# Start-up path of the fused adaLN, gated-scan and MoE kernel: earlier PE warm-up, split modulation load and its semaphores, and deferred second-block variance on ScalarE

A Trainium2 kernel in raw Bass, reviewed for correctness before it was run.

## The reference

~~~python
import numpy as np
import jax
import jax.numpy as jnp
def _softmax(x, axis=-1):
    return jax.nn.softmax(x, axis=axis)
def _gelu(x):
    return jax.nn.gelu(x, approximate=True)
def _silu(x):
    return jax.nn.silu(x)
def _sigmoid(x):
    return jax.nn.sigmoid(x)
def _layernorm(x, axis=-1, eps=1e-05):
    m = jnp.mean(x, axis=axis, keepdims=True)
    v = jnp.var(x, axis=axis, keepdims=True)
    return (x - m) / jnp.sqrt(v + eps)
def _scatter_add(tgt, idx, src, axis=0):
    return tgt.at[idx].add(src)
def _segment_sum(src, seg, n):
    return jax.ops.segment_sum(src, seg, n)
kernel_name = 'mk_adaln_d1_jaxref_r2_8eb56f'
def setup_inputs(seed: int=0):
    np.random.seed(seed)
    _w = jnp.asarray
    def _L0_attn_setup():
        import jax, jax.numpy as jnp
        import numpy as np
        DIM = 512
        EPS = 1e-12
        def _rmsnorm(x, gamma):
            norm = jnp.sqrt(jnp.sum(x * x, axis=-1, keepdims=True))
            scale = jnp.asarray(np.sqrt(x.shape[-1]), x.dtype)
            return x / jnp.maximum(norm, EPS) * scale * gamma
        key = jax.random.key(seed)
        k1, k2, k3 = jax.random.split(key, 3)
        b, n, d = (2, 2048, DIM)
        x = jax.random.normal(k1, (b, n, d), dtype=jnp.float32)
        w_qkva = jax.random.normal(k2, (3 * d, d), dtype=jnp.float32) * (1.0 / np.sqrt(d))
        gamma = jnp.ones((d,), dtype=jnp.float32)
        return {'x': x, 'gamma': gamma, 'w_qkva': w_qkva}
    _L0_attn_in = _L0_attn_setup()
    def _L0_ffn_setup():
        import jax, jax.numpy as jnp
        import numpy as np
        K = 2
        CAP_FACTOR = 1.25
        key = jax.random.key(seed)
        ks = jax.random.split(key, 6)
        B, T, C, H, E = (8, 1024, 512, 2048, 8)
        return {'x': jax.random.normal(ks[0], (B, T, C), dtype=jnp.float32), 'Wr': jax.random.normal(ks[1], (C, E), dtype=jnp.float32) * 0.02, 'W1': jax.random.normal(ks[2], (E, C, H), dtype=jnp.float32) * 0.02, 'b1': jax.random.normal(ks[3], (E, H), dtype=jnp.float32) * 0.02, 'W2': jax.random.normal(ks[4], (E, H, C), dtype=jnp.float32) * 0.02, 'b2': jax.random.normal(ks[5], (E, C), dtype=jnp.float32) * 0.02}
    _L0_ffn_in = _L0_ffn_setup()
    _L0_c = _w((lambda *s: np.random.randn(*s).astype(np.float32) * 0.05)(4, 512))
    _L0_wmod = _w((lambda *s: np.random.randn(*s).astype(np.float32) * 0.05)(512, 6 * 512) * 512 ** (-0.5))
    _d = {'L0_attn_x': _L0_attn_in['x'], 'L0_attn_gamma': _L0_attn_in['gamma'], 'L0_attn_w_qkva': _L0_attn_in['w_qkva'], 'L0_ffn_Wr': _L0_ffn_in['Wr'], 'L0_ffn_W1': _L0_ffn_in['W1'], 'L0_ffn_b1': _L0_ffn_in['b1'], 'L0_ffn_W2': _L0_ffn_in['W2'], 'L0_ffn_b2': _L0_ffn_in['b2'], 'L0_c': _L0_c, 'L0_wmod': _L0_wmod}
    _x0 = _d['L0_attn_x']
    _d['L0_attn_x'] = jax.random.normal(jax.random.fold_in(jax.random.key(seed), 1), (4, 2048, 512), dtype=_x0.dtype)
    del _x0
    return _d
def reference(L0_attn_x, L0_attn_gamma, L0_attn_w_qkva, L0_ffn_Wr, L0_ffn_W1, L0_ffn_b1, L0_ffn_W2, L0_ffn_b2, L0_c, L0_wmod):
    def _L0_attn_ref(x, gamma, w_qkva):
        import jax, jax.numpy as jnp
        import numpy as np
        DIM = 512
        EPS = 1e-12
        def _rmsnorm(x, gamma):
            norm = jnp.sqrt(jnp.sum(x * x, axis=-1, keepdims=True))
            scale = jnp.asarray(np.sqrt(x.shape[-1]), x.dtype)
            return x / jnp.maximum(norm, EPS) * scale * gamma
        d = x.shape[-1]
        xn = _rmsnorm(x, gamma)
        qkva = jnp.einsum('bnd,ed->bne', xn, w_qkva)
        q, kv, a = (qkva[..., :d], qkva[..., d:2 * d], qkva[..., 2 * d:])
        a = jax.nn.sigmoid(a)
        def binary_operator(e_i, e_j):
            a_i, kv_i = e_i
            a_j, kv_j = e_j
            return (a_j * a_i, a_j * kv_i + kv_j)
        _, kv_scan = jax.lax.associative_scan(binary_operator, (a, kv), axis=1)
        return q * kv_scan
    def _L0_ffn_ref(x, Wr, W1, b1, W2, b2):
        import jax, jax.numpy as jnp
        import numpy as np
        K = 2
        CAP_FACTOR = 1.25
        B, T, C = x.shape
        E = Wr.shape[1]
        capacity = int(T / E * CAP_FACTOR)
        probs = jax.nn.softmax(x @ Wr, axis=-1)
        topk_probs, topk_experts = jax.lax.top_k(probs, K)
        S = T * K
        e_flat = topk_experts.reshape(B, S)
        p_flat = topk_probs.reshape(B, S)
        x_rep = jnp.repeat(x, K, axis=1)
        onehot = jax.nn.one_hot(e_flat, E, dtype=jnp.int32)
        pos_all = jnp.cumsum(onehot, axis=1) - onehot
        pos = jnp.take_along_axis(pos_all, e_flat[..., None], axis=-1)[..., 0]
        keep = pos < capacity
        pos_c = jnp.minimum(pos, capacity - 1)
        b_idx = jnp.broadcast_to(jnp.arange(B)[:, None], (B, S))
        buf = jnp.zeros((E, B, capacity, C), dtype=x.dtype)
        buf = buf.at[e_flat, b_idx, pos_c].add(x_rep * keep[..., None].astype(x.dtype))
        h = jax.nn.relu(jnp.einsum('ebnc,ech->ebnh', buf, W1) + b1[:, None, None, :])
        y = jnp.einsum('ebnh,ehc->ebnc', h, W2) + b2[:, None, None, :]
        y_tok = y[e_flat, b_idx, pos_c]
        y_tok = y_tok * keep[..., None].astype(x.dtype) * p_flat[..., None]
        out = y_tok.reshape(B, T, K, C).sum(axis=2)
        return out
    x = L0_attn_x
    mod = (_silu(L0_c) @ L0_wmod).reshape(L0_c.shape[0], 6, 1, -1)
    sa, ca, ga, sb, cb, gb = (mod[:, 0], mod[:, 1], mod[:, 2], mod[:, 3], mod[:, 4], mod[:, 5])
    ga = (2 * (ga >= 0) - 1) * jnp.maximum(jnp.abs(ga), 0.25)
    gb = (2 * (gb >= 0) - 1) * jnp.maximum(jnp.abs(gb), 0.25)
    h = _layernorm(x, axis=-1) * (1 + ca) + sa
    x = x + ga * _L0_attn_ref(h, L0_attn_gamma, L0_attn_w_qkva)
    h = _layernorm(x, axis=-1) * (1 + cb) + sb
    x = x + gb * _L0_ffn_ref(h, L0_ffn_Wr, L0_ffn_W1, L0_ffn_b1, L0_ffn_W2, L0_ffn_b2)
    return x
_drawn_inputs = setup_inputs
def setup_inputs(seed=0):
    import zlib
    import numpy as np
    out = dict(_drawn_inputs(seed))
    spreads = {'L0_attn_gamma': (1.0, 0.2)}
    factors = {'L0_ffn_Wr': 4.154,
     'L0_ffn_W1': 4.39,
     'L0_ffn_b1': 8.0,
     'L0_ffn_W2': 3.63,
     'L0_ffn_b2': 26.619}
    for name, (base, spread) in spreads.items():
        noise = np.random.default_rng([zlib.crc32(name.encode()), seed]).standard_normal(out[name].shape)
        drawn = base * np.exp(spread * noise) if base else spread * noise
        out[name] = jnp.asarray(drawn.astype(out[name].dtype))
    for name, factor in factors.items():
        out[name] = (out[name] * factor).astype(out[name].dtype)
    return out
~~~

## The kernel before

This version passed the check below.

Parts that the change does not touch are left out, as marked.

~~~python
from contextlib import ExitStack
import concourse.bass as bass
from concourse import mybir
ALU = mybir.AluOpType
ACT = mybir.ActivationFunctionType
AX = mybir.AxisListType.X
F32 = mybir.dt.float32
F16 = mybir.dt.float16
I32 = mybir.dt.int32
ABSMAX = bass.bass_isa.ReduceOp.absmax
P = 128
B, T, D = 4, 2048, 512
TOKENS = B * T
KC = D // P
E = 8
H = 2048
HC = H // P
CAP = int(T / E * 1.25)
SLOTS = B * CAP
NSLOTS = E * SLOTS
BLK = 512
TB = BLK // P
NB = TOKENS // BLK
BPB = T // BLK
UNIT = 2 * CAP
UT = UNIT // P
ROW = 2 * D + 8
META = D
KEXP = 4
HID_SHIFT = 2.0 ** -9
B1_SHIFT = 2.0 ** -18
TINY = 2.0 ** -100
FAR = 1.0e6
MODW = 6 * D + 8
NCH = 14
NRT = 28
XSCALE = 16.0
BIG = 1.0e30
MOD_LINKS = 14
MOD_BANK = {0: 6, 1: 5, 2: 2, 3: 3, 4: 4, 5: 1}
ROW_DONE = {1: 1, 0: 2, 2: 3, 3: 4, 4: 5, 5: 6}
WQ_LINKS = 12
WLINKS = 20
W2_MAX = (14, 16, 18, 20)
W2_SCALE = 21
W2_HI = (24, 26, 28, 30)
W2_LO = (25, 27, 29, 31)
NP = HC // 2
PERIOD = 7
SLOT_P1, SLOT_P2, SLOT_P6, SLOT_P5, SLOT_P7, SLOT_P4, SLOT_P3 = 0, 3, 4, 6, 8, 12, 16
SLOT_R0, SLOT_R1, SLOT_H11, SLOT_R2, SLOT_H22, SLOT_Q21, SLOT_H21, SLOT_H12 = 1, 5, 5, 9, 11, 13, 14, 18
SLOT_C11, SLOT_L11, SLOT_C22, SLOT_L22, SLOT_L21, SLOT_C12, SLOT_L12 = 4, 6, 10, 12, 15, 17, 20
NSLOT = PERIOD * (NP - 1) + SLOT_L12 + 1
NLINK = 12
WARM = 48
PLAIN = 2
W2_NEXT = 6
EXPONENT = 0x7F800000
def build_program(nc, x, gamma, wq, wr, w1, b1, w2, b2, ct, wmod, out):
    xf = x.rearrange("b t d -> (b t) d")
    rows = nc.dram_tensor("slot_rows", [NSLOTS, ROW // 2], I32, kind="Internal").ap()
    mod_rows = nc.dram_tensor("mod_rows", [B, MODW], F32, kind="Internal").ap()
    with ExitStack() as ctx:
        def sb(name, shape, dt):
            return ctx.enter_context(nc.sbuf_tensor(name, shape, dt))
        def sem(name):
            return ctx.enter_context(nc.semaphore(name))
        def sems(name, n):
            return [sem(f"{name}{i}") for i in range(n)]
        reg_a = sb("reg_a", [P, 2 * KC * H], F16)
        reg_b = sb("reg_b", [P, 2 * HC * D], F16)
        reg_c = sb("reg_c", [P, 2 * HC * UNIT], F16)
        reg_d = sb("reg_d", [P, 4 * 2048], F32)
        reg_e = sb("reg_e", [P, 15392], F32)
        w1s = [reg_a[:, (1 - s) * KC * H:(2 - s) * KC * H].rearrange("p (c h) -> p c h", c=KC) for s in range(2)]
        w2s = reg_b[:, :].rearrange("p (s c d) -> p s c d", s=2, c=HC)
        hid = reg_c[:, :].rearrange("p (s c n) -> p s c n", s=2, c=HC)
        stage = reg_d[:, :].rearrange("p (q n) -> p q n", q=4)
        xbuf = reg_b[:, :].bitcast(F32).rearrange("p (s t d) -> p s t d", s=4, t=TB)
        wqs = reg_c[:, 0:8 * 3 * D].rearrange("p (s c e) -> p s c e", s=2, c=KC)
# ... lines 81 to 141 left out
        upper = sb("upper", [P, P], F16)
        ones = sb("ones", [P, P], F16)
        junk = sb("junk", [P, 3, BLK], mybir.dt.bfloat16)
        cts = sb("cts", [P, KC, B], F32)
        csig = sb("csig", [P, KC, B], F32)
        silc = sb("silc", [P, KC, B], F32)
# ... lines 148 to 204 left out
        sli = sb("sli", [P, 2, 2, TB], I32)
        idi = sb("idi", [P, TB], I32)
        idf = sb("idf", [P, TB], F32)
        ecur = sb("ecur", [P, 1], F32)
        meta = sb("meta", [P, 2, UT, 3], F32)
        midx = sb("midx", [P, 2, UT], I32)
        gt = sb("gt", [P, 3, UT], F32)
        b1r = sb("b1r", [P, HC], F32)
        b1s = sb("b1s", [P, B, HC], F32)
        wmx = sb("wmx", [P, 8], F32)
        wm = sb("wm", [P, 2, 11], F32)
        wmg = sb("wmg", [P, 2], F32)
        wex = sb("wex", [P, 2], F32)
        wsc = sb("wsc", [P, 2], F32)
        wis = sb("wis", [P, 2], F32)
        bank = [ctx.enter_context(nc.psum_tensor(f"bank{i}", [P, 512], F32)) for i in range(8)]
        bank_a, bank_kv, bank_q, bank_t, bank_r = bank[0], bank[1:3], bank[3:5], bank[5:7], bank[7]
        def turn_bank(n, t):
            return (bank[5], bank[6], bank[4], bank[7])[t] if n == NB - 1 else bank_t[t % 2]
        bank_h, bank_y = bank[0:4], [bank[4], bank[7]]
        bank_u, bank_p2, bank_v = bank[0:3], bank[6], [bank[3], bank[5]]
        s_const = sem("s_const")
        s_zrow = sem("s_zrow")
        s_cd = sem("s_cd")
        s_small = sem("s_small")
        s_wmod = sems("s_wmod", 6)
        s_wqraw = sems("s_wqraw", KC)
        s_wmax = sem("s_wmax")
        s_mod0 = sem("s_mod0")
        s_mrow1 = sem("s_mrow1")
        s_spread = sem("s_spread")
        s_pm = sem("s_pm")
        s_warm = sem("s_warm")
        s_pmt = sem("s_pmt")
        s_modc2 = sem("s_modc2")
        s_csig = sem("s_csig")
        s_silc = sem("s_silc")
        s_modmm = sem("s_modmm")
        s_dch = sem("s_dch")
        s_modw = sem("s_modw")
        s_max0 = sem("s_max0")
        s_maxt = sem("s_maxt")
        s_modc = sem("s_modc")
        s_wch0 = sem("s_wch0")
        s_gat = sem("s_gat")
        s_shb = sem("s_shb")
        s_wqhi = sem("s_wqhi")
        s_wqlo = sem("s_wqlo")
        s_init = sem("s_init")
        s_x = sems("s_xin", 4)
        s_ma = sem("s_ma")
        s_mb = sem("s_mb")
# ... lines 257 to 275 left out
        s_x2 = sem("s_x2")
        s_out = sems("s_out", 4)
        s_nm2 = sem("s_nm2")
        s_var2 = sem("s_var2")
# ... lines 280 to 289 left out
        s_pos = sem("s_pos")
        s_send = sems("s_send", 2)
        s_stg = sems("s_stg", 4)
        s_b1 = sem("s_b1")
        s_b2 = sem("s_b2")
# ... lines 295 to 300 left out
        s_inv = sem("s_inv")
        s_g = sems("s_g", 2)
        s_xt = sem("s_xt")
        s_meta = sem("s_meta")
# ... lines 305 to 308 left out
        s_hlo = sem("s_hlo")
        s_fill = sems("s_fill", 4)
        s_rel = sems("s_rel", 4)
        s_nch = sem("s_nch")
        s_ahi = sem("s_ahi")
# ... lines 314 to 344 left out
        s_yo = sem("s_yo")
        s_add = sems("s_add", 2)
        s_added = sem("s_added")
        s_passed = sem("s_passed")
# ... lines 349 to 363 left out
        def rt_at(q, j):
            return (BPB * NRT + 1) * q + NRT * j + NRT + 1
        def tok(ap, n):
            return ap[bass.ds(n * BLK, BLK), :].rearrange("(t p) d -> p t d", p=P)
        def fill_max(e, which):
            return 8 * (e - 1) + 2 * which
        def fill_w1(e):
            return 8 * (e - 1) + 4
        def fill_w2(e):
            return 8 * (e - 1) + 6
        def pairs_to(v):
            return NP * (v - PLAIN)
        rows16 = rows.bitcast(F16)
        def slot_cols(v):
            return rows16[bass.ds(v * UNIT, UNIT), 0:2 * D]
        def slot_meta(v):
            return rows[bass.ds(v * UNIT, UNIT), META:META + 4].rearrange("(t p) n -> p t n", p=P)
        @block.sync
        def _(sp):
            def load_x(q, j):
                sp.dma_start(xbuf[:, j, :, :], tok(xf, 4 * q + j)).then_inc(s_x[j], 16)
            def load_mod(q, k, s):
                src = mod_rows[bass.ds(q, 1), k * D:(k + 2) * D].to_broadcast([P, 2 * D])
                dst = mods[:, (0 if k == 0 else 2):(2 if k == 0 else 4), :].rearrange("p m d -> p (m d)")
                sp.dma_start(dst, src).then_inc(s, 16)
            sp.dma_start(cts[:, :, :], ct).then_inc(s_small, 16)
            sp.dma_start(gam[:, :], gamma).then_inc(s_small, 16)
            sp.dma_start(wrr[:, :, :], wr).then_inc(s_small, 16)
            wm = wmod.rearrange("(c p) n -> p c n", p=P)
            def load_wmod(m):
                dst = (stage[:, m, :] if m < 4 else wmod_hi[:, m - 4, :]).rearrange("p (c n) -> p c n", c=KC)
                sp.dma_start(dst, wm[:, :, m * D:(m + 1) * D]).then_inc(s_wmod[m], 16)
            def load_wq(c):
                sp.dma_start(wq_raw[:, c, :], wq[c * P:(c + 1) * P, :]).then_inc(s_wqraw[c], 16)
            load_wmod(1)
            load_x(0, 0)
            load_wmod(0)
            load_wq(0)
            load_wq(1)
            load_wmod(2)
            load_wq(2)
            load_wmod(3)
            load_wq(3)
            load_wmod(4)
            load_wmod(5)
            def fill(e, b):
                s0 = e * SLOTS + b * CAP
                z0 = b % 2 * (P // 2)
                half, whole = (s0, s0 + P // 2) if z0 else (s0 + 2 * P, s0)
                sp.dma_start(rows[whole:whole + 2 * P, :].rearrange("(t p) n -> p t n", p=P),
                             zrow[:, :].unsqueeze(1).to_broadcast([P, 2, ROW // 2])).then_inc(s_init, 16)
                sp.dma_start(rows[half:half + P // 2, :], zrow[z0:z0 + P // 2, :]).then_inc(s_init, 16)
            def turn_x(q, j):
                n = 4 * q + j
                wait_alone(sp, s_qkv, 12 * (n - 1))
                for t in range(TB):
                    wait_alone(sp, s_xlo, TB * n + t + 1)
                    sp.dma_start_transpose(xns[:, j % 2, :, :, t * P:(t + 1) * P].rearrange("p s c n -> p (s c) n"),
                                           xrow[:, t, :]).then_inc(s_xn, 16)
            def turn_h(q, j):
# ... lines 424 to 428 left out
            def step(q, j, i):
# ... lines 430 to 461 left out
                if i == 0:
                    for c in range(4):
                        sp.dma_start(stage[:, c, :], w1[0, c * P:(c + 1) * P, :]).then_inc(s_stg[c], 16)
                    sp.dma_start(b1r[:, :], b1[0, :, :]).then_inc(s_b1, 16)
                if has(i, -1):
# ... lines 467 to 480 left out
            def load_w2(e):
                for c in range(4):
                    wait(sp, s_wlo, 8 * e + c + 1)
                    sp.dma_start(stage[:, c, :].rearrange("p (c d) -> p c d", c=4),
                                 w2[e, c * 4 * P:(c + 1) * 4 * P, :]
                                 .rearrange("(c p) d -> p c d", p=P)).then_inc(s_stg[c], 16)
# ... lines 487 to 502 left out
            def bring_w2(e, n, f):
                for q in range(4):
                    c0 = 8 * f + 2 * q
                    bring(n + f, q, w2[e, c0 * P:(c0 + 2) * P, :].rearrange("(c p) d -> p c d", p=P))
            def next_unit(v):
                if v == PLAIN:
# ... lines 509 to 562 left out
        def _(pool):
# ... lines 564 to 615 left out
            def all_max(e, which):
# ... lines 617 to 619 left out
                else:
                    wait_alone(pool, s_nch, NLINK * (e - 1) + (8 if which else 3))
                    src = wm[:, which, 9:10]
                g.partition_all_reduce(wmg[:, which:which + 1], src, P, ABSMAX).then_inc(s_wall, 1)
            rstd1(0)
# ... lines 625 to 636 left out
            rstd2(NB - 1)
            g.partition_all_reduce(pmy[:, 1:2], pmy[:, 0:1], P, ABSMAX).then_inc(s_warm, 1)
            scatter(NB - 2)
            all_max(0, 1)
            scatter(NB - 1)
            for k in range(4):
                pool.wait_ge(s_out[k], 16 * BPB)
            for e in range(E):
                for u in range(2):
                    if e + 1 < E and u == 1:
                        all_max(e + 1, 1)
                    for t in range(UT):
                        if e + 1 < E and u == 0 and t == (2 if e else 3):
                            all_max(e + 1, 0)
                        i = UT * u + t
                        wait_alone(pool, s_yo, 2 * UT * e + i + 1)
                        g.indirect_dma_start(
                            out=out, out_offset=bass.IndirectOffsetOnAxis(ap=midx[:, u, t:t + 1], axis=0),
                            in_=yo[:, i % 2, :], in_offset=None, compute_op=ALU.add).then_inc(s_add[i % 2], 16)
                        wait(pool, s_add[i % 2], 16 * (UT * e + i // 2 + 1))
                        pool.sem_inc(s_added, 1)
        @block.scalar
        def _(act):
            a = nc.scalar
            act.sem_inc(s_hhi, 4)
            act.wait_ge(s_small, 48)
            a.activation(csig[:, :, :], cts[:, :, :], ACT.Sigmoid).then_inc(s_csig, 1)
            def stats1(q, j):
                n = 4 * q + j
                wait(act, s_x[j], 16 * (q + 1))
                for t in range(TB):
                    if t < 2:
                        wait(act, s_var1, TB * (n - 1) + t + 3)
                    else:
                        wait(act, s_sum1, TB * n + t - 1)
                    a.activation(junka[:, t % 2, :], xbuf[:, j, t, :], ACT.Copy,
                                 accum_out=sum1[:, t:t + 1]).then_inc(s_sum1, 1)
                wait(act, s_sum1, TB * n + TB)
                wait(act, s_a1, TB * n)
                a.activation(nm1[:, 0, :], sum1[:, :], ACT.Copy, scale=-1.0 / D).then_inc(s_nm1, 1)
                a.activation(nm1[:, 1, :], sum1[:, :], ACT.Copy, scale=-(float(D) ** -1.5)).then_inc(s_nm1, 1)
                wait(act, s_nm1, 2 * n + 2)
                wait(act, s_r1, n)
                for t in range(TB):
                    if t >= 2:
                        wait(act, s_var1, TB * n + t - 1)
                    a.activation(junka[:, t % 2, :], xbuf[:, j, t, :], ACT.Square, bias=nm1[:, 1, t:t + 1],
                                 scale=float(D) ** -0.5, accum_out=vs1[:, t:t + 1]).then_inc(s_var1, 1)
            def square(n):
                wait(act, s_rn, n)
                for t in range(TB):
                    wait(act, s_h1, TB * n + t + 1)
                    wait(act, s_sq, TB * n + t - 1)
                    dst = junka[:, 2, :] if t % 2 == 0 else junk[:, 0, :]
                    a.activation(dst, h1[:, t, :], ACT.Square, scale=float(D) ** -0.5 / XSCALE,
                                 accum_out=ss1[:, t:t + 1]).then_inc(s_sq, 1)
            def hi1(n):
                wait(act, s_xn, 16 * TB * n)
                wait(act, s_rn, n + 1)
                for t in range(TB):
                    a.activation(xrow[:, t, 0:D], h1[:, t, :], ACT.Copy, scale=rn1[:, t:t + 1]).then_inc(s_xhi, 1)
            def mean2(q, j):
                n = 4 * q + j
                wait(act, s_x2, TB * n + TB)
                wait(act, s_a2, TB * n)
                a.activation(nm2[:, 0, :], sum2[:, :], ACT.Copy, scale=-1.0 / D).then_inc(s_nm2, 1)
                a.activation(nm2[:, 1, :], sum2[:, :], ACT.Copy, scale=-(float(D) ** -1.5)).then_inc(s_nm2, 1)
# ... lines 704 to 721 left out
                    wait(act, s_ht, 16 * TB * (n - 1))
                for t in range(t0, t1):
                    wait(act, s_h2, TB * n + t + 1)
                    a.activation(row[:, n % 2, t, 0:D], h2[:, t, :], ACT.Copy).then_inc(s_rhi, 1)
            def sent(n):
                wait(act, s_send[n % 2], 2 * TB * 16 * (n // 2 + 1))
            stats1(0, 0)
            def mod_copy(m):
                act.wait_ge(s_modmm, ROW_DONE[m])
                if m == 5:
                    act.wait_ge(s_modc, 1)
                a.activation(modr[0:B, m * D:(m + 1) * D], bank[MOD_BANK[m]][0:B, :], ACT.Copy,
                             bias=1.0 if m == 4 else 0.0).then_inc(s_modc2, 1)
            mod_copy(0)
            act.wait_ge(s_spread, 2)
            a.activation(mods[:, 0, :], bank[0][:, :], ACT.Copy).then_inc(s_mod0, 1)
            square(0)
            hi1(0)
            act.wait_ge(s_wch0, WQ_LINKS - 4)
            for c in range(KC):
                act.wait_ge(s_wqraw[c], 16)
            for c in range(KC):
                a.activation(wqs[:, 0, c, :], wq_raw[:, c, :], ACT.Copy, scale=gsc[:, c:c + 1]).then_inc(s_wqhi, 1)
            for m in range(2, 6):
                mod_copy(m)
            stats1(0, 1)
            act.wait_ge(s_wch0, WQ_LINKS)
            def sigmoid(n, c):
                wait(act, s_qkv, 12 * n + 3 * c + 1)
                wait(act, s_scn, KC * n + c - 1)
                if n == NB - 1 and c == 0:
                    act.wait_ge(s_out[1], 16 * BPB)
                    act.wait_ge(s_a2, TB * (NB - 2))
                a.activation(sig_of(n)[:, c % 2, :], bank_a[:, :], ACT.Sigmoid, scale=iq[:, 0:1]).then_inc(s_sig, 1)
            def step(q, j, i):
                n = 4 * q + j
                if has(i, 0):
                    sigmoid(n, 0)
                if has(i, 1):
                    square(n + 1)
                if has(i, -1):
                    pq, pj = rel(q, j, -1)
                    mean2(pq, pj)
                if i == 0:
                    sigmoid(n, 1)
                if has(i, 1):
                    hi1(n + 1)
                if has(i, 0) and i > 0:
                    sigmoid(n, 1)
                if has(i, -2):
                    exps(n - 2)
                if has(i, -1):
                    var2(n - 1, 0, TB)
                if has(i, 0):
                    sigmoid(n, 2)
                    sigmoid(n, 3)
                if has(i, -1):
                    row_hi(n - 1, 0, TB)
                if has(i, 2):
                    stats1(*rel(q, j, 2))
                if 6 <= i <= 8:
                    w_hi_quarter(0, 0, i - 6)
                if i == 14:
                    w_hi_quarter(0, 0, 3)
            def w_hi_quarter(e, which, c):
# ... lines 787 to 790 left out
                else:
# ... lines 792 to 794 left out
                    d = w2s[:, 0, 4 * c:4 * c + 4, :].rearrange("p c d -> p (c d)")
                a.activation(d, stage[:, c, :], ACT.Copy, scale=wsc[:, which:which + 1]).then_inc(s_whi, 1)
            def w_hi(e, which):
                for c in range(4):
# ... lines 799 to 865 left out
            def w2_hi(e, k):
# ... lines 867 to 869 left out
                wait(act, s_mm2, 2 * UT * e + 1)
                c0 = 8 * f + 2 * q
                a.activation(w2s[:, 0, c0:c0 + 2, :], stage_q[:, q, :, :], ACT.Copy,
                             scale=wsc[:, 1:2]).then_inc(s_chi, 1)
            def w_cast(w, q, f, s):
# ... lines 875 to 899 left out
                        wait(act, s_tlo, v - PLAIN + 1)
                        for t in range(NSLOT):
                            for p in range(NP):
                                pair_step(v, p, t - PERIOD * p)
                            if u == 0 and t % PERIOD == 3 and t // PERIOD < 8:
                                w2_hi(e, t // PERIOD)
                    if u == 1 and e + 1 < E:
                        blocks_hi(e + 1, 0)
                        sums_hi(e + 1, 0)
                    if PLAIN <= v + 1 < 2 * E:
                        x_hi(v + 1)
                    if u == 1 and e + 1 < E:
                        blocks_hi(e + 1, 1)
                        sums_hi(e + 1, 1)
        @block.vector
        def _(dve):
            v_ = nc.vector
            links = [0]
            def link(ins):
                links[0] += 1
                ins.then_inc(s_dch, 1)
                dve.wait_ge(s_dch, links[0])
            dve.sem_inc(s_rt, NRT + 1)
            dve.sem_inc(s_hlo, 4)
            dve.sem_inc(s_yd, 2)
            for e in range(E):
                v_.memset(rev[:, :, e:e + 1], float(E - e)).then_inc(s_cd, 1)
                v_.memset(lim[:, e:e + 1], float(e * SLOTS + CAP)).then_inc(s_cd, 1)
                v_.memset(cm[:, e:e + 1], e * SLOTS / P).then_inc(s_cd, 1)
                v_.memset(cb[:, e:e + 1], e * SLOTS / P).then_inc(s_cd, 1)
            dve.wait_ge(s_csig, 1)
            dve.wait_ge(s_small, 48)
            v_.tensor_tensor(silc[:, :, :], csig[:, :, :], cts[:, :, :], ALU.mult).then_inc(s_silc, 1)
            v_.memset(ecur[:, :], 0.0).then_inc(s_cd, 1)
            v_.memset(ones32[:, :], 1.0).then_inc(s_cd, 1)
            v_.memset(ones[:, :], 1.0).then_inc(s_cd, 1)
            v_.memset(modr[0:B, 6 * D:MODW], 0.0).then_inc(s_cd, 1)
            dve.wait_ge(s_const, 3)
            v_.tensor_copy(idf[:, :], idi[:, :]).then_inc(s_cd, 1)
            def apply1(q, j, part):
                n = 4 * q + j
                if part == 0:
                    wait(dve, s_nm1, 2 * n + 1)
                    wait(dve, s_xlo, TB * n)
                    if j == 0:
                        wait(dve, s_ma, 16 * q)
                    for t in range(TB):
                        v_.scalar_tensor_tensor(h1[:, t, :], xbuf[:, j, t, :], nm1[:, 0, t:t + 1], mods[:, 1, :],
                                                ALU.add, ALU.mult).then_inc(s_a1, 1)
                else:
                    wait(dve, s_r1, n + 1)
                    if n == 0:
                        dve.wait_ge(s_mod0, 1)
                    for t in range(TB):
                        wait(dve, s_a1, TB * n + t + 1)
                        v_.scalar_tensor_tensor(h1[:, t, :], h1[:, t, :], rs1[:, t:t + 1], mods[:, 0, :],
                                                ALU.mult, ALU.add).then_inc(s_h1, 1)
            def lo1(n, t0=0, t1=TB):
                for t in range(t0, t1):
                    wait(dve, s_xhi, TB * n + t + 1)
                    v_.scalar_tensor_tensor(xrow[:, t, D:2 * D], h1[:, t, :], rn1[:, t:t + 1], xrow[:, t, 0:D],
# ... lines 961 to 965 left out
                    wait(dve, s_rlo, TB * n)
                    if j == 0:
                        wait(dve, s_mb, 16 * (q + 1))
                    for t in range(TB):
                        v_.scalar_tensor_tensor(h2[:, t, :], xbuf[:, j, t, :], nm2[:, 0, t:t + 1], mods[:, 3, :],
                                                ALU.add, ALU.mult).then_inc(s_a2, 1)
                else:
                    wait(dve, s_r2, n + 1)
                    for t in range(TB):
                        wait(dve, s_a2, TB * n + t + 1)
                        v_.scalar_tensor_tensor(h2[:, t, :], h2[:, t, :], rs2[:, t:t + 1], mods[:, 2, :],
                                                ALU.mult, ALU.add).then_inc(s_h2, 1)
            def add_y(n, j, t):
                wait(dve, s_t2, TB * n + t + 1)
                wait(dve, s_nm2, 2 * n)
                v_.scalar_tensor_tensor(xbuf[:, j, t, :], turn_bank(n, t)[:, :], 1.0, xbuf[:, j, t, :],
                                        ALU.mult, ALU.add, accum_out=sum2[:, t:t + 1]).then_inc(s_x2, 1)
            def pow2(lk, mx, ex, s_out, i_out):
                lk(v_.tensor_scalar(mx, mx, TINY, None, ALU.max))
                lk(v_.tensor_scalar(ex.bitcast(I32), mx.bitcast(I32), EXPONENT, None, ALU.bitwise_and))
                lk(v_.tensor_scalar(s_out.bitcast(I32), ex.bitcast(I32), -1.0, float((254 + KEXP) << 23),
                                    ALU.mult, ALU.add))
                lk(v_.tensor_scalar(i_out.bitcast(I32), ex.bitcast(I32), float(-(KEXP << 23)), None, ALU.add))
            dve.wait_ge(s_const, 5)
            v_.tensor_copy(zrow[:, :].bitcast(F32)[:, META + 3:META + 4], zid[:, :]).then_inc(s_zrow, 1)
            dve.wait_ge(s_small, 48)
            v_.tensor_reduce(mx0[:, 1:2], wrr[:, :, :].rearrange("p c e -> p (c e)"), AX, ALU.max,
                             apply_absolute_value=True).then_inc(s_max0, 1)
            v_.tensor_reduce(mx0[:, 2:3], gam[:, :], AX, ALU.max, apply_absolute_value=True).then_inc(s_max0, 1)
            def gate(m):
                gsrc = modr[0:B, m * D:(m + 1) * D]
                link(v_.tensor_scalar(modt[0:B, 0:D], gsrc, 0.0, 2.0, ALU.is_ge, ALU.mult))
                link(v_.scalar_tensor_tensor(modt[0:B, D:2 * D], gsrc, -1.0, gsrc, ALU.mult, ALU.max))
                link(v_.tensor_scalar(modt[0:B, D:2 * D], modt[0:B, D:2 * D], 0.25, None, ALU.max))
                link(v_.scalar_tensor_tensor(gsrc, modt[0:B, 0:D], -1.0, modt[0:B, D:2 * D], ALU.add, ALU.mult))
            wlinks = [0]
            def wlink(ins):
                wlinks[0] += 1
                ins.then_inc(s_wch0, 1)
                dve.wait_ge(s_wch0, wlinks[0])
            dve.wait_ge(s_modmm, ROW_DONE[1])
            v_.tensor_scalar(modr[0:B, D:2 * D], bank[MOD_BANK[1]][0:B, :], 1.0, None, ALU.add).then_inc(s_mrow1, 1)
            dve.wait_ge(s_spread, 1)
            v_.tensor_copy(mods[:, 1, :], bank[1][:, :]).then_inc(s_modc, 1)
            dve.wait_ge(s_modc, 1)
            apply1(0, 0, 0)
            def wq_max(c):
                dve.wait_ge(s_wqraw[c], 16)
                v_.tensor_reduce(mxw[:, c:c + 1], wq_raw[:, c, :], AX, ALU.max,
                                 apply_absolute_value=True).then_inc(s_wmax, 1)
            wq_max(0)
# ... lines 1017 to 1144 left out
            def step(q, j, i):
# ... lines 1146 to 1189 left out
                if 1 <= i <= 4:
                    w_max_quarter(0, 0, i - 1)
                if i == 4:
                    w_scale_head(0, 0)
                if has(i, -1):
                    apply2(pq, pj, 1)
                if i == 15:
                    w_lo(0, 0, 2)
                if has(i, 0):
                    mix(q, j, 2)
                if i == 15:
                    w_lo(0, 0, 3)
                if i == 4:
                    pm_reduce()
                if has(i, -1):
                    lo2(n - 1, pj)
                if has(i, 0):
                    mix(q, j, 3)
                if i == 0:
                    dve.wait_ge(s_modc2, 5)
                    gate(5)
                    assert links[0] == MOD_LINKS
                    for u in range(2):
                        v_.tensor_scalar(rowf[:, u, :, META + 3], idf[:, :], float((u - 2) * BLK), None,
                                         ALU.add).then_inc(s_cd, 1)
                    dve.wait_ge(s_cd, 4 * E + 7)
                if i == 4:
                    pm_copy()
                    w_scale_tail(0, 0, 7)
                    b1_scale(0)
            def w_link(e, which, k, ins):
                ins.then_inc(s_wch, 1)
                wait(dve, s_wch, WLINKS * e + 11 * which + k)
            def w_max_quarter(e, which, c):
                wait(dve, s_stg[c], 16 * (2 * e + which + 1))
                v_.tensor_reduce(wmx[:, c:c + 1], stage[:, c, :], AX, ALU.max,
                                 apply_absolute_value=True).then_inc(s_wch, 1)
            def w_scale_head(e, which):
                def lk(k, ins):
                    w_link(e, which, k, ins)
                if which == 0:
                    wait(dve, s_b1, 16 * (e + 1))
                    lk(5, v_.tensor_reduce(wmx[:, 6:7], b1r[:, :], AX, ALU.max, apply_absolute_value=True))
                    lk(6, v_.tensor_scalar(wmx[:, 4:5], wmx[:, 6:7], shmax[:, 0:1], None, ALU.mult))
                else:
                    wait(dve, s_wch, WLINKS * e + 11 * which + 4)
                lk(7 - 2 * which, v_.tensor_reduce(wmx[:, 5:6], wmx[:, 0:5 - which], AX, ALU.max))
                return 7 - 2 * which
            def w_scale_tail(e, which, k0):
                k = [k0]
                def lk(ins):
# ... lines 1241 to 1263 left out
            def w_lo(e, which, c):
# ... lines 1265 to 1269 left out
                if e == 0 and which == 1 and c == 0:
                    for k in range(4):
                        dve.wait_ge(s_out[k], 16 * BPB)
                v_.scalar_tensor_tensor(lo, stage[:, c, :], wsc[:, which:which + 1], hi,
                                        ALU.mult, ALU.subtract).then_inc(s_wlo, 1)
            def take_meta(e, u):
# ... lines 1276 to 1317 left out
            def max_piece(e, which, k):
                f, q = k // 4, k % 4
                wait(dve, s_fill[q], 16 * (fill_max(e, which) + f + 1))
                v_.tensor_reduce(wm[:, which, k:k + 1], stage_q[:, q, :, :].rearrange("p c h -> p (c h)"), AX, ALU.max,
                                 apply_absolute_value=True).then_inc(s_rel[q], 1)
            def scale_head(e, which):
                for q in range(4):
                    wait(dve, s_rel[q], fill_max(e, which) + 2)
                if which == 0:
                    wait(dve, s_b1, 16 * (e + 1))
                    n_link(e, 1, v_.tensor_reduce(wm[:, 0, 10:11], b1r[:, :], AX, ALU.max, apply_absolute_value=True))
                    n_link(e, 2, v_.tensor_scalar(wm[:, 0, 8:9], wm[:, 0, 10:11], shmax[:, 0:1], None, ALU.mult))
                    n_link(e, 3, v_.tensor_reduce(wm[:, 0, 9:10], wm[:, 0, 0:9], AX, ALU.max))
                else:
                    n_link(e, 8, v_.tensor_reduce(wm[:, 1, 9:10], wm[:, 1, 0:8], AX, ALU.max))
            def scale_tail(e, which):
                k = [8 if which else 3]
# ... lines 1335 to 1374 left out
            def w2_lo(e, k):
                f, q = k // 4, k % 4
                c0 = 8 * f + 2 * q
                wait(dve, s_chi, 8 * (e - 1) + k + 1)
                v_.scalar_tensor_tensor(w2s[:, 1, c0:c0 + 2, :], stage_q[:, q, :, :], wsc[:, 1:2],
                                        w2s[:, 0, c0:c0 + 2, :], ALU.mult, ALU.subtract).then_inc(s_rel[q], 1)
            def w_rest(w, q, f, s):
                hi, lo = (w[k][:, :, f * wide:(f + 1) * wide] for k in range(2))
# ... lines 1383 to 1425 left out
            def plain_unit(u):
                for i in range(2 * HC):
# ... lines 1428 to 1432 left out
                    if u == 0:
# ... lines 1434 to 1438 left out
                        if i in W2_LO:
                            w_lo(0, 1, W2_LO.index(i))
                    elif i >= W2_NEXT and i % 3 == 0 and (i - W2_NEXT) // 3 < 8:
                        max_piece(1, 1, (i - W2_NEXT) // 3)
            def pairs(v):
# ... lines 1444 to 1504 left out
                    wait(dve, s_meta, v + 1)
                    v_.scalar_tensor_tensor(gt[:, 0, :], meta[:, u, :, 2], ecur[:, 0:1], meta[:, u, :, 0],
                                            ALU.is_equal, ALU.mult).then_inc(s_gate, 1)
                    v_.scalar_tensor_tensor(gt[:, 1, :], meta[:, u, :, 2], ecur[:, 0:1], meta[:, u, :, 1],
                                            ALU.not_equal, ALU.mult).then_inc(s_gate, 1)
                    wait(dve, s_gate, 7 * e + 3 * u + 2)
                    v_.tensor_tensor(gt[:, 2, :], gt[:, 0, :], gt[:, 1, :], ALU.add).then_inc(s_gate, 1)
                    if v < PLAIN:
                        plain_unit(u)
                    else:
                        pairs(v)
                    if u == 1 and e + 1 < E:
                        scale_head(e + 1, 1)
                    for t in range(UT):
                        beside_outputs(e, u, t)
                        outputs(e, u, t)
                        if t == 1 and v + 1 < 2 * E:
                            take_meta(e + u, 1 - u)
                wait(dve, s_gate, 7 * e + 6)
                v_.tensor_scalar(ecur[:, :], ecur[:, :], 1.0, None, ALU.add).then_inc(s_gate, 1)
                wait(dve, s_gate, 7 * e + 7)
        @block.tensor
        def _(pe):
            mm, tr = nc.tensor.matmul, nc.tensor.transpose
            pe.sem_inc(s_mm2, 1)
            pe.wait_ge(s_cd, 4 * E + 3)
            for k in range(WARM):
                mm(bank[2][:, 0:P], ones[:, :], ones[:, :], start=True, stop=True)
            pe.wait_ge(s_silc, 1)
            def mod_spread(m):
                ins = mm(bank[m][:, :], ones32[0:1, :], modr[0:1, m * D:(m + 1) * D], start=True, stop=True)
                ins.then_inc(s_spread, 1)
            def mod_mm(m, c0=0, c1=KC):
                wm = (stage[:, m, :] if m < 4 else wmod_hi[:, m - 4, :]).rearrange("p (c n) -> p c n", c=KC)
                pe.wait_ge(s_wmod[m], 16)
                for c in range(c0, c1):
                    ins = mm(bank[MOD_BANK[m]][0:B, :], silc[:, c, :], wm[:, c, :], start=c == 0, stop=c == KC - 1)
                if c1 == KC:
                    ins.then_inc(s_modmm, 1)
            mod_mm(1)
            pe.wait_ge(s_mrow1, 1)
            mod_spread(1)
            mod_mm(0)
            pe.wait_ge(s_modc2, 1)
            mod_spread(0)
            mod_mm(2)
            mod_mm(3)
            pe.wait_ge(s_const, 7)
            pe.wait_ge(s_max0, 3)
            tr(bank[7][0:3, 0:P], mx0[:, 0:3], ident32[:, :]).then_inc(s_maxt, 1)
            pe.wait_ge(s_max0, 4)
            mm(bank[7][:, P:P + 3], ones32[0:3, :], maxd[0:3, :], start=True, stop=True).then_inc(s_maxt, 1)
            mod_mm(4)
            pe.wait_ge(s_modc, 1)
            mod_mm(5)
            def turn_gate():
                pe.wait_ge(s_dch, 4)
                for c in range(KC):
                    ins = tr(bank[7][:, 256 + c * B:256 + (c + 1) * B],
                             modr[0:B, 2 * D + c * P:2 * D + (c + 1) * P], ident32[0:B, 0:B])
                ins.then_inc(s_gat, 1)
            def turn_y(q, j, t, i):
                n = 4 * q + j
                wait(pe, s_y, KC * n)
                if n == NB:
                    wait(pe, s_x2, TB * (n - 1))
                    wait(pe, s_rt, rt_at(B - 1, BPB - 3) + NCH + 2)
                elif t >= 2:
                    wait(pe, s_x2, TB * (n - 1) + t - 1)
                else:
# ... lines 1575 to 1590 left out
            def positions(n, q, j):
# ... lines 1592 to 1594 left out
                for k in range(TB - 1):
                    mm(o[:, k + 1:, :], ones[:, :], mh[:, k:k + 1, :].to_broadcast([P, TB - 1 - k, E]), start=False, stop=False)
                ins = mm(o, ones[:, :], cm[:, :].unsqueeze(1).to_broadcast([P, TB, E]), start=False, stop=True)
                ins.then_inc(s_pos, 1)
            def qkv(q, j, c, kind):
                n = 4 * q + j
                dst = (bank_a, bank_kv[c % 2], bank_q[c % 2])[kind]
                if kind == 0:
                    wait(pe, s_sig, KC * n + c)
                elif kind == 1:
                    wait(pe, s_scn, KC * n + c - 1)
                else:
# ... lines 1607 to 1767 left out
def kernel(**inputs):
# ... lines 1769 to 1773 left out
    laid = {
# ... lines 1775 to 1781 left out
        "b2": f["L0_ffn_b2"],
        "ct": np.ascontiguousarray(f["L0_c"].reshape(B, KC, P).transpose(2, 1, 0)),
        "wmod": f["L0_wmod"],
    }
    nc = bacc.Bacc("TRN2", target_bir_lowering=False, num_devices=1)
    args = [nc.dram_tensor(f"in_{k}", a.shape, mb.dt.from_np(a.dtype), kind="ExternalInput").ap() for k, a in laid.items()]
    out = nc.dram_tensor("out_0_dram", (TOKENS + P, D), mb.dt.float32, kind="ExternalOutput").ap()
# ... lines 1789 to 1792 left out
~~~

## The change

The change shortens the time until the first modulation row and the first sigmoid. `cts` and chunk 1 of `wmod` are loaded first on their own semaphores, the chunk in two halves so that its matmuls start on the first half, and the PE warm-up waits only for the `ones` memset and runs half as many matmuls. On ScalarE the block statistics are split into `sums1` and `squares1`, and block 1's squares move behind the first sigmoid of step 0. The counts on `s_small` and `s_cd` are lowered to match the increments that moved away.

~~~diff
--- before.py
+++ after.py
@@ -51,9 +51,9 @@
 SLOT_R0, SLOT_R1, SLOT_H11, SLOT_R2, SLOT_H22, SLOT_Q21, SLOT_H21, SLOT_H12 = 1, 5, 5, 9, 11, 13, 14, 18
 SLOT_C11, SLOT_L11, SLOT_C22, SLOT_L22, SLOT_L21, SLOT_C12, SLOT_L12 = 4, 6, 10, 12, 15, 17, 20
 NSLOT = PERIOD * (NP - 1) + SLOT_L12 + 1
 NLINK = 12
-WARM = 48
+WARM = 24
 PLAIN = 2
 W2_NEXT = 6
 EXPONENT = 0x7F800000
 def build_program(nc, x, gamma, wq, wr, w1, b1, w2, b2, ct, wmod, out):
@@ -226,8 +226,11 @@
         s_const = sem("s_const")
         s_zrow = sem("s_zrow")
         s_cd = sem("s_cd")
         s_small = sem("s_small")
+        s_ones = sem("s_ones")
+        s_ct = sem("s_ct")
+        s_wmod1 = sems("s_wmod1h", 2)
         s_wmod = sems("s_wmod", 6)
         s_wqraw = sems("s_wqraw", KC)
         s_wmax = sem("s_wmax")
         s_mod0 = sem("s_mod0")
@@ -385,18 +388,20 @@
             def load_mod(q, k, s):
                 src = mod_rows[bass.ds(q, 1), k * D:(k + 2) * D].to_broadcast([P, 2 * D])
                 dst = mods[:, (0 if k == 0 else 2):(2 if k == 0 else 4), :].rearrange("p m d -> p (m d)")
                 sp.dma_start(dst, src).then_inc(s, 16)
-            sp.dma_start(cts[:, :, :], ct).then_inc(s_small, 16)
+            sp.dma_start(cts[:, :, :], ct).then_inc(s_ct, 16)
+            wm = wmod.rearrange("(c p) n -> p c n", p=P)
+            for k in range(2):
+                sp.dma_start(stage[:, 1, k * 2 * D:(k + 1) * 2 * D].rearrange("p (c n) -> p c n", c=2),
+                             wm[:, 2 * k:2 * k + 2, D:2 * D]).then_inc(s_wmod1[k], 16)
             sp.dma_start(gam[:, :], gamma).then_inc(s_small, 16)
             sp.dma_start(wrr[:, :, :], wr).then_inc(s_small, 16)
-            wm = wmod.rearrange("(c p) n -> p c n", p=P)
             def load_wmod(m):
                 dst = (stage[:, m, :] if m < 4 else wmod_hi[:, m - 4, :]).rearrange("p (c n) -> p c n", c=KC)
                 sp.dma_start(dst, wm[:, :, m * D:(m + 1) * D]).then_inc(s_wmod[m], 16)
             def load_wq(c):
                 sp.dma_start(wq_raw[:, c, :], wq[c * P:(c + 1) * P, :]).then_inc(s_wqraw[c], 16)
-            load_wmod(1)
             load_x(0, 0)
             load_wmod(0)
             load_wq(0)
             load_wq(1)
@@ -658,11 +663,14 @@
         @block.scalar
         def _(act):
             a = nc.scalar
             act.sem_inc(s_hhi, 4)
-            act.wait_ge(s_small, 48)
+            act.wait_ge(s_ct, 16)
             a.activation(csig[:, :, :], cts[:, :, :], ACT.Sigmoid).then_inc(s_csig, 1)
             def stats1(q, j):
+                sums1(q, j)
+                squares1(q, j)
+            def sums1(q, j):
                 n = 4 * q + j
                 wait(act, s_x[j], 16 * (q + 1))
                 for t in range(TB):
                     if t < 2:
@@ -674,8 +682,10 @@
                 wait(act, s_sum1, TB * n + TB)
                 wait(act, s_a1, TB * n)
                 a.activation(nm1[:, 0, :], sum1[:, :], ACT.Copy, scale=-1.0 / D).then_inc(s_nm1, 1)
                 a.activation(nm1[:, 1, :], sum1[:, :], ACT.Copy, scale=-(float(D) ** -1.5)).then_inc(s_nm1, 1)
+            def squares1(q, j):
+                n = 4 * q + j
                 wait(act, s_nm1, 2 * n + 2)
                 wait(act, s_r1, n)
                 for t in range(TB):
                     if t >= 2:
@@ -743,9 +753,9 @@
             for c in range(KC):
                 a.activation(wqs[:, 0, c, :], wq_raw[:, c, :], ACT.Copy, scale=gsc[:, c:c + 1]).then_inc(s_wqhi, 1)
             for m in range(2, 6):
                 mod_copy(m)
-            stats1(0, 1)
+            sums1(0, 1)
             act.wait_ge(s_wch0, WQ_LINKS)
             def sigmoid(n, c):
                 wait(act, s_qkv, 12 * n + 3 * c + 1)
                 wait(act, s_scn, KC * n + c - 1)
@@ -756,8 +766,10 @@
             def step(q, j, i):
                 n = 4 * q + j
                 if has(i, 0):
                     sigmoid(n, 0)
+                if i == 0:
+                    squares1(0, 1)
                 if has(i, 1):
                     square(n + 1)
                 if has(i, -1):
                     pq, pj = rel(q, j, -1)
@@ -921,19 +933,18 @@
                 dve.wait_ge(s_dch, links[0])
             dve.sem_inc(s_rt, NRT + 1)
             dve.sem_inc(s_hlo, 4)
             dve.sem_inc(s_yd, 2)
+            v_.memset(ones[:, :], 1.0).then_inc(s_ones, 1)
             for e in range(E):
                 v_.memset(rev[:, :, e:e + 1], float(E - e)).then_inc(s_cd, 1)
                 v_.memset(lim[:, e:e + 1], float(e * SLOTS + CAP)).then_inc(s_cd, 1)
                 v_.memset(cm[:, e:e + 1], e * SLOTS / P).then_inc(s_cd, 1)
                 v_.memset(cb[:, e:e + 1], e * SLOTS / P).then_inc(s_cd, 1)
             dve.wait_ge(s_csig, 1)
-            dve.wait_ge(s_small, 48)
             v_.tensor_tensor(silc[:, :, :], csig[:, :, :], cts[:, :, :], ALU.mult).then_inc(s_silc, 1)
             v_.memset(ecur[:, :], 0.0).then_inc(s_cd, 1)
             v_.memset(ones32[:, :], 1.0).then_inc(s_cd, 1)
-            v_.memset(ones[:, :], 1.0).then_inc(s_cd, 1)
             v_.memset(modr[0:B, 6 * D:MODW], 0.0).then_inc(s_cd, 1)
             dve.wait_ge(s_const, 3)
             v_.tensor_copy(idf[:, :], idi[:, :]).then_inc(s_cd, 1)
             def apply1(q, j, part):
@@ -987,9 +998,9 @@
                                     ALU.mult, ALU.add))
                 lk(v_.tensor_scalar(i_out.bitcast(I32), ex.bitcast(I32), float(-(KEXP << 23)), None, ALU.add))
             dve.wait_ge(s_const, 5)
             v_.tensor_copy(zrow[:, :].bitcast(F32)[:, META + 3:META + 4], zid[:, :]).then_inc(s_zrow, 1)
-            dve.wait_ge(s_small, 48)
+            dve.wait_ge(s_small, 32)
             v_.tensor_reduce(mx0[:, 1:2], wrr[:, :, :].rearrange("p c e -> p (c e)"), AX, ALU.max,
                              apply_absolute_value=True).then_inc(s_max0, 1)
             v_.tensor_reduce(mx0[:, 2:3], gam[:, :], AX, ALU.max, apply_absolute_value=True).then_inc(s_max0, 1)
             def gate(m):
@@ -1211,9 +1222,9 @@
                     assert links[0] == MOD_LINKS
                     for u in range(2):
                         v_.tensor_scalar(rowf[:, u, :, META + 3], idf[:, :], float((u - 2) * BLK), None,
                                          ALU.add).then_inc(s_cd, 1)
-                    dve.wait_ge(s_cd, 4 * E + 7)
+                    dve.wait_ge(s_cd, 4 * E + 6)
                 if i == 4:
                     pm_copy()
                     w_scale_tail(0, 0, 7)
                     b1_scale(0)
@@ -1526,19 +1537,22 @@
         @block.tensor
         def _(pe):
             mm, tr = nc.tensor.matmul, nc.tensor.transpose
             pe.sem_inc(s_mm2, 1)
-            pe.wait_ge(s_cd, 4 * E + 3)
+            pe.wait_ge(s_ones, 1)
             for k in range(WARM):
                 mm(bank[2][:, 0:P], ones[:, :], ones[:, :], start=True, stop=True)
             pe.wait_ge(s_silc, 1)
             def mod_spread(m):
                 ins = mm(bank[m][:, :], ones32[0:1, :], modr[0:1, m * D:(m + 1) * D], start=True, stop=True)
                 ins.then_inc(s_spread, 1)
             def mod_mm(m, c0=0, c1=KC):
                 wm = (stage[:, m, :] if m < 4 else wmod_hi[:, m - 4, :]).rearrange("p (c n) -> p c n", c=KC)
-                pe.wait_ge(s_wmod[m], 16)
                 for c in range(c0, c1):
+                    if m == 1:
+                        pe.wait_ge(s_wmod1[c // 2], 16)
+                    elif c == c0:
+                        pe.wait_ge(s_wmod[m], 16)
                     ins = mm(bank[MOD_BANK[m]][0:B, :], silc[:, c, :], wm[:, c, :], start=c == 0, stop=c == KC - 1)
                 if c1 == KC:
                     ins.then_inc(s_modmm, 1)
             mod_mm(1)
~~~

## The check

The check is the build for the chip, then a run in the instruction-level simulator with its race detector on. The run must end, and the outputs must be finite and agree with the reference within bounds. The ways it can end:

A. it passes
B. a data race: two accesses to the same memory (SBUF, PSUM or DRAM) that nothing orders, a PSUM bank conflict among them
C. a semaphore race: a wait that different increments can meet, or an increment or clear that is not ordered with a wait and can change what the wait sees
D. deadlock or hang: instructions wait on each other for ever, whether the build finds the cycle, the simulator stops, or the run times out
E. NaN or inf turns up in an output or on the way
F. wrong values: finite, but they differ from the reference by more than the check allows
G. a read of memory that was never written or still holds another tile's data, or an access out of bounds
H. the build refuses the kernel: no space, an operand or instruction that the hardware rules do not allow, or a check of the builder such as low-precision accumulation
I. the chip stops the program with an error

## The review, before the run

Parts of the kernel are left out, so some orders below rest on the visible chain.

**Semaphore counts.**
- `s_small` now gets two DMAs, `gam` and `wrr`. The remaining visible wait, `dve.wait_ge(s_small, 32)`, needs both. A left-out wait for 48 would hang, but no visible line has one.
- `s_cd` gets 4E from the loop, then `ecur`, `ones32`, the `modr` tail and `idf`, which makes 4E+4. The two `rowf` writes bring it to 4E+6, and the wait was lowered to `4 * E + 6`.
- `s_ones`, `s_ct` and each `s_wmod1[k]` have one producer and one threshold, so no foreign increment can meet a wait.
- `s_wmod[1]` loses its only producer, and `mod_mm` no longer waits on it for `m == 1`.

**`cts`.** DVE lost its own wait before `silc`. The order is DMA, `s_ct`, ScalarE's sigmoid, `s_csig`, DVE. The old code already relies on such transitive orders: `lo1` writes `xrow` behind `s_xhi`, while ScalarE waited for `s_xn`.

**`stage[:, 1, :]`.** Each half covers 1024 columns, viewed as `c=2, n=512`, from `wm[:, 2k:2k+2, D:2D]`. This is the same layout as the old whole load. Matmul `c` waits for `s_wmod1[c // 2]`, so chunks 0–1 use the first half and 2–3 the second. A wait inside the accumulation group is harmless, because no other group opens in bank 5 meanwhile.

**`ones`, `ones32`, `cm`.** PE waits for `s_ones` before the warm-up. The old wait `4 * E + 3` also covered `ones32` and `cm`. Now `mod_spread(1)` reads `ones32` behind `s_mrow1`, which a later DVE instruction raises. That relies on DVE completing in order. The Trainium skill's VectorE page warns about a same-engine read with no semaphore, but here the reader waits on the completion of a later DVE instruction. The `idf` read in step 0 appears to rest on the same order: no visible `s_cd` wait precedes it. `ones32[0:3, :]` is behind `s_max0`, also raised later by DVE. `cm` is read in `positions`, along with `mh`, much later.

**`squares1(0, 1)`.**
- `junka`: `squares1` waits for `s_nm1 >= 4`. Those copies waited for `s_sum1 >= 8`, so the sum writes are finished.
- `vs1`: `wait(act, s_r1, 1)` holds until block 0's variance has been consumed.
- `stats1(0, 2)` at the end of step 0 waits for `s_var1` 7 and 8, which `squares1(0, 1)` raises earlier in the same ScalarE stream. This also protects `nm1[:, 1, :]`.
- `xbuf[:, 1]` is overwritten by `add_y` on DVE, after `s_var1`, `s_r1` and `apply1(0, 1, 1)`.

**Deadlock.** Block 1's variance now follows `sigmoid(0, 0)`, which needs `s_qkv >= 1`, the first `a` chunk of block 0. That needs `wqs`, block 0's transposes and the scale chain. ScalarE issues `hi1(0)` and the `s_wqhi` copies in the prologue, before `sums1(0, 1)`, so DVE's matching low parts need nothing from block 1's squares. DVE may then stop at `apply1(0, 1, 1)` for `s_r1 >= 2`, but PE can still finish the first `a` chunk. `square(1)` follows `squares1` and precedes `sigmoid(0, 1)`, as before. The cycle would close if DVE put something PE needs for that chunk behind `apply1(0, 1, 1)`. That order is not visible and deserves the least trust.

**Build and numerics.** Four more semaphores are allocated, and the visible names suggest that they still fit. In the SP block, `wm` is assigned before both its uses. In bank 2 `mod_mm(2)` overwrites rows `0:B` with `start`, and no visible line reads the other warm-up results, so `WARM` cannot affect values. The arithmetic is otherwise unchanged.

Chances: A 0.84, B 0.05, C 0.01, D 0.06, E 0.005, F 0.01, G 0.01, H 0.01, I 0.005.

Forecast: A

## The result

The version passed the check.

## An earlier try

An earlier version of this change failed with a semaphore race:

~~~text
SemaphoreRace: PE (I-13511) waits for semaphore $107 s_wmod1 >= 16, which can be met by SP (I-53) (incremented it to 16) and also by SP (I-54) (incremented it to 32): on hardware the wait may pass after either.
~~~

From that version to this one:

~~~diff
--- before.py
+++ after.py
@@ -223,18 +223,19 @@
             return (bank[5], bank[6], bank[4], bank[7])[t] if n == NB - 1 else bank_t[t % 2]
         bank_h, bank_y = bank[0:4], [bank[4], bank[7]]
         bank_u, bank_p2, bank_v = bank[0:3], bank[6], [bank[3], bank[5]]
         s_const = sem("s_const")
         s_zrow = sem("s_zrow")
         s_cd = sem("s_cd")
         s_small = sem("s_small")
         s_ones = sem("s_ones")
         s_ct = sem("s_ct")
+        s_wmod1 = sems("s_wmod1h", 2)
         s_wmod = sems("s_wmod", 6)
         s_wqraw = sems("s_wqraw", KC)
         s_wmax = sem("s_wmax")
         s_mod0 = sem("s_mod0")
         s_mrow1 = sem("s_mrow1")
         s_spread = sem("s_spread")
         s_pm = sem("s_pm")
         s_warm = sem("s_warm")
         s_pmt = sem("s_pmt")
@@ -386,19 +387,19 @@
                 sp.dma_start(xbuf[:, j, :, :], tok(xf, 4 * q + j)).then_inc(s_x[j], 16)
             def load_mod(q, k, s):
                 src = mod_rows[bass.ds(q, 1), k * D:(k + 2) * D].to_broadcast([P, 2 * D])
                 dst = mods[:, (0 if k == 0 else 2):(2 if k == 0 else 4), :].rearrange("p m d -> p (m d)")
                 sp.dma_start(dst, src).then_inc(s, 16)
             sp.dma_start(cts[:, :, :], ct).then_inc(s_ct, 16)
             wm = wmod.rearrange("(c p) n -> p c n", p=P)
             for k in range(2):
                 sp.dma_start(stage[:, 1, k * 2 * D:(k + 1) * 2 * D].rearrange("p (c n) -> p c n", c=2),
-                             wm[:, 2 * k:2 * k + 2, D:2 * D]).then_inc(s_wmod[1], 16)
+                             wm[:, 2 * k:2 * k + 2, D:2 * D]).then_inc(s_wmod1[k], 16)
             sp.dma_start(gam[:, :], gamma).then_inc(s_small, 16)
             sp.dma_start(wrr[:, :, :], wr).then_inc(s_small, 16)
             def load_wmod(m):
                 dst = (stage[:, m, :] if m < 4 else wmod_hi[:, m - 4, :]).rearrange("p (c n) -> p c n", c=KC)
                 sp.dma_start(dst, wm[:, :, m * D:(m + 1) * D]).then_inc(s_wmod[m], 16)
             def load_wq(c):
                 sp.dma_start(wq_raw[:, c, :], wq[c * P:(c + 1) * P, :]).then_inc(s_wqraw[c], 16)
             load_x(0, 0)
             load_wmod(0)
@@ -1541,20 +1542,22 @@
             for k in range(WARM):
                 mm(bank[2][:, 0:P], ones[:, :], ones[:, :], start=True, stop=True)
             pe.wait_ge(s_silc, 1)
             def mod_spread(m):
                 ins = mm(bank[m][:, :], ones32[0:1, :], modr[0:1, m * D:(m + 1) * D], start=True, stop=True)
                 ins.then_inc(s_spread, 1)
             def mod_mm(m, c0=0, c1=KC):
                 wm = (stage[:, m, :] if m < 4 else wmod_hi[:, m - 4, :]).rearrange("p (c n) -> p c n", c=KC)
                 for c in range(c0, c1):
-                    if m == 1 or c == c0:
-                        pe.wait_ge(s_wmod[m], 16 * (c // 2 + 1) if m == 1 else 16)
+                    if m == 1:
+                        pe.wait_ge(s_wmod1[c // 2], 16)
+                    elif c == c0:
+                        pe.wait_ge(s_wmod[m], 16)
                     ins = mm(bank[MOD_BANK[m]][0:B, :], silc[:, c, :], wm[:, c, :], start=c == 0, stop=c == KC - 1)
                 if c1 == KC:
                     ins.then_inc(s_modmm, 1)
             mod_mm(1)
             pe.wait_ge(s_mrow1, 1)
             mod_spread(1)
             mod_mm(0)
             pe.wait_ge(s_modc2, 1)
             mod_spread(0)
~~~

## Which parts matter

Each of these was run through the same check:

- the change without its part at lines 935 to 991 (from `v_.memset(ones[:, :], 1.0).then_inc(s_cd, 1)`) of the kernel before: failed with a data race ("RaceCondition: Single-core race (core 0) / WRITE(ones) without proper synchronization with prior op READ(ones) which is PE instruction #24, but this WRITE is only synchronized with PE instructions through #0. / Prior Instruction I-13509 :  PE Matmult out=[dt.float32@bank2_set:[[512, 128], [1, 128]]] in=[dt.float16@ones_set:[[128, 128], [1, 128]], dt.float16@ones_set:[[128, 128], [1, 128]]] start_tensor_calc=True stop_tensor_calc=True tile_size=(128, 128) tile_position=(0, 0) ")
- the change without its part at lines 1215 to 1541 (from `dve.wait_ge(s_cd, 4 * E + 7)`) of the kernel before: deadlocked ("DeadlockException: Deadlock detected! / simulate(): machine quiescent with 48 timeline(s) still parked — deadlock: /   core 0 I-1303: parked on SemWait { wait: SyncWait { sync_type: semaphore, id: 153, ant_name: Some("s_sq"), wait_mode: sem_ge_imm, wait_value: Some(4), wait_reg: None }, receive_overhead_ns: 8 }")

## Why

**Split load of `wmod` chunk 1.** Each half now has its own semaphore: the DMA ends in `.then_inc(s_wmod1[k], 16)`, and matmul `c` waits with `pe.wait_ge(s_wmod1[c // 2], 16)`. Half `k` holds source chunks `2k` and `2k+1`, so chunks 0–1 wait for the first DMA and 2–3 for the second.

The earlier try put both halves on `s_wmod[1]` and waited for 16, then 32. It failed: the wait for 16 "can be met by SP (I-53) ... and also by SP (I-54)". The Trainium skill's page on DMA gives the chip's side. Completion increments of two DMAs in flight on one semaphore can mix, so a count of 16 need not mean that the first has landed. `s_small` also takes two DMAs, but its visible wait is for 32, the full sum.

**The old wait in `mod_mm`.** `s_wmod[1]` has lost its only producer, so `pe.wait_ge(s_wmod[m], 16)` must not run for `m == 1`. The run without lines 1215 to 1541 restores that wait, and also restores `s_cd, 4 * E + 3` on PE and `4 * E + 7` on DVE. It deadlocked.

By the code, in order:
- PE passes the warm-up, since `s_cd` reaches 4E+4, and stops in `mod_mm(1)`, its first modulation product.
- DVE stops in its prologue at `dve.wait_ge(s_modmm, ROW_DONE[1])`.
- ScalarE stops in `mod_copy(0)`, which stands before `square(0)`.

`square(0)` is therefore never issued, and that fits the printed waiter on `s_sq` at 4. The tool line shows only this late victim; its engine is not shown.

The wait `4 * E + 7` would hang too, because the increments are 4E in the loop, four more up to `idf`, and two for `rowf`, or 4E+6. DVE reaches it only in step 0, after the point where that run stopped, so the run does not test it alone.

**The move of the `ones` memset.** PE now starts its warm-up on `pe.wait_ge(s_ones, 1)`. This is safe because the early memset is the only one left in the visible code. The run without lines 935 to 991 keeps the old memset beside the new one. It failed with "WRITE(ones) without proper synchronization with prior op READ(ones)". The reader it prints takes both inputs from `ones` and writes bank 2, which is the form of a warm-up matmul. Nothing makes DVE wait for PE there, and writing the same 1.0 again does not excuse the overlap.

That variant also restores `dve.wait_ge(s_small, 48)` against 32 increments. That would hang, but the race was reported first.

**`ones32`, no longer covered by PE's first wait.** `mod_spread(1)` reads it behind `pe.wait_ge(s_mrow1, 1)`. A DVE instruction later than the memset raises `s_mrow1`. The race detector accepted this order.

**Deferred squares.** `squares1(0, 1)` runs after `sigmoid(0, 0)` and before `square(1)`. It waits for `s_nm1` at 4 and `s_r1` at 1, so the new row sums are scaled and block 0's `vs1` has been consumed. The next `sums1` waits for `s_var1` at 7 and 8, which this call has already raised on the same engine. A cycle would need PE's first `a` chunk to depend on work that waits behind block 1's variance, such as what DVE issues after `apply1(0, 1, 1)`. The passing run shows no such cycle.

**Not settled.** No run isolates the split of `stats1`, the removed DVE wait before `silc`, or the shorter warm-up. Waits on `s_cd` or `s_small` in left-out lines were not counted by hand; the pass alone speaks for them.

## On a chip

The simulator accepted orders that rest on DVE completing in order, such as `ones32` reaching PE through `s_mrow1`; the Trainium skill's VectorE page says the drain after an instruction is no data-visibility fence, though in its measurement, of reads on the same engine, one intervening DVE instruction removed the stale read; several stand between here, but the reader is PE, which that measurement does not cover. Whether the kernel runs faster with 24 warm-up matmuls is not shown.

## The review in hindsight

The forecast was right. One step that bore on it was the count "`s_ones`, `s_ct` and each `s_wmod1[k]` have one producer and one threshold, so no foreign increment can meet a wait". That is the very point on which the earlier try failed. The note that "`s_wmod[1]` loses its only producer, and `mod_mm` no longer waits on it" and the sum of 4E+6 also named the waits that cannot stay as they were.

There is one small gap. For `ones`, the review checked that `s_ones` has one producer and that PE waits for it. It left the deleted memset out of the `s_cd` sum but did not say that a second write left in the old place would overlap the warm-up reads. The run with that deletion left out shows that the deletion is needed beside the new wait.

The place named for least trust, a cycle through `apply1(0, 1, 1)`, did not occur.

## What to carry to other kernels

When one DMA is split so that its reader can start on the first part, give each part its own semaphore; partial thresholds on a shared one can be met by the wrong part. When a producer moves to a new semaphore, find every wait on the old one and recount its increments, since a single stale wait can hang the kernel and the tool may name a waiter far downstream. When a write is moved earlier to release a reader sooner, make sure that no copy of it remains after the release, even one that stores the same value.
